# A change to a kernel

A Trainium2 kernel in raw Bass. Each change is traced through the code before it is run; then its result is given, and at the end why.

## The inputs

From the reference program:

~~~python
kernel_name = 'mk_gps_d1_gnn_r32_a1e355'
~~~

The reference program's inputs, by name, type and shape:

~~~text
x: float32 [3125, 256]
src: int32 [50000]
dst: int32 [50000]
edge_weight: float32 [50000]
L0_gnn_W: float32 [512, 256]
L0_gnn_b: float32 [256]
L0_mix_w_qkv: float32 [768, 256, 5]
L0_mix_bn_gamma: float32 [768]
L0_mix_bn_beta: float32 [768]
L0_mix_w_dw: float32 [768, 1, 5]
L0_mix_w_pw: float32 [768, 32, 1]
L0_mix_w_res: float32 [256, 512, 1]
L0_mix_b_res: float32 [256]
L0_ffn_Wr: float32 [256, 8]
L0_ffn_br: float32 [8]
L0_ffn_ln_g: float32 [8, 256]
L0_ffn_ln_b: float32 [8, 256]
L0_ffn_W1: float32 [8, 256, 1024]
L0_ffn_b1: float32 [8, 1024]
L0_ffn_W2: float32 [8, 1024, 256]
L0_ffn_b2: float32 [8, 256]
~~~

## The kernel

This version passes the check below. Parts that the changes do not touch are left out, as marked.

~~~python
from contextlib import ExitStack
import numpy as np
import concourse.bass as bass
from concourse import mybir
ALU = mybir.AluOpType
ACT = mybir.ActivationFunctionType
AX = mybir.AxisListType.X
F32 = mybir.dt.float32
BF16 = mybir.dt.bfloat16
F16 = mybir.dt.float16
I32 = mybir.dt.int32
I16 = mybir.dt.int16
ds = bass.ds
N, C, E = 3125, 256, 50000
T = 125
NT = N // T
EC = E // T
KC = 20
NK = EC // KC
GE = 32
NQ = GE
NF = 5
CODE = 0x3000
EG = 8
BG = 128 // GE
KG = (KC * T + 2 * NT * (GE - 1)) // GE
assert NK * KC == EC and KG <= 128
GM = (EC * T + NT * (GE - 1)) // GE
# ... lines 29 to 34 stand in the diff
RL = 3
BQ = 100
assert SB <= 2 * BQ and EU <= UP and UP % 12 == 0
SPARE = 2 * BQ * EG
MID = float(KG * GE // 2)
Q3 = 768
OC = Q3 // 128
NG = 16
TC = 500
NE, H = 8, 1024
TB = (2 * N + NE * 127) // 128
ZG = NE + 2
ZW = C + ZG
LA = [0, 3, 6, 9, 12, 13]
LN_ = 3
WIDE = 6
ROUND = 12582912.0
CEIL = 127.0 / 128 - 0.5 + 1.0 / 256
FLOOR = -0.5 + 1.0 / 256
SR = 8
YB = 5
AHEAD = 10
EARLY = 3
G0 = OC * 7
G1 = G0 + 9
GT = EU - 182
GH = 6
# ... lines 62 to 68 stand in the diff
    return (n - 1.0) / n - 0.5 + 0.5 / n
def down(n):
    return -0.5 + 0.5 / n
LN_EPS = 1e-5
MAXNORM = float(np.float32(1.0 - 1e-5))
REACH = float(np.arctanh(np.float64(MAXNORM)))
MIN_NORM = 1e-15
ATT_EPS = 1e-15
GR = 2 * RS
def need(eng, sem, count):
    if isinstance(count, int) and count <= 0:
        return
    eng.wait_ge(sem, count)
def over(eng, count, ring, body, ahead=0, peel=1):
    last = (count - ahead) // ring
    for t in range(min(peel * ring, count)):
        body(t, t % ring, t // ring)
    if last > peel:
        with eng.Fori(peel, last) as i:
            for s in range(ring):
                body(i * ring + s, s, i)
    for t in range(max(peel, last) * ring, count):
        body(t, t % ring, t // ring)
def tiles_to(k):
    return AHEAD + min((NT - AHEAD) * k // (NK - 1), NT - AHEAD)
def mark(seg):
    return G1 + (EU - GT - G1) * seg // SEG
def build(nc, io):
    with ExitStack() as ctx:
        def sb(name, shape, dt=F32):
            return ctx.enter_context(nc.sbuf_tensor(name, shape, dt))
        def sem(name):
            return ctx.enter_context(nc.semaphore(name))
        A = sb("arena_a", [128, OC * N])
        CC = sb("arena_c", [128, NT * C + 2 * N + GR * C])
        D = sb("arena_d", [128, 4 * H])
        ED = sb("arena_e", [128, 4 * H])
        X = sb("x", [128, NT, C])
# ... lines 107 to 114 left out
            def cut(n, dt=F32):
                a = area[:, at[0]:at[0] + n]
                at[0] += n
                return a if dt == F32 else a.bitcast(dt)
            return cut
        HC = A[:, :].rearrange("p (j n) -> p j n", j=OC)
        W1 = A[:, 0:NE * 2 * H].rearrange("p (e k h) -> p e k h", e=NE, k=2)
        b2s = A[:, NE * 2 * H:NE * 2 * H + NE * C].rearrange("p (e c) -> p e c", e=NE)
        ACC = CC[0:T, 2 * N:2 * N + NT * C].rearrange("p (t c) -> p t c", t=NT)
        S = CC[:, 0:2 * N]
        HT = S.rearrange("p (k n) -> p k n", k=2)
        R = CC[:, NT * C + 2 * N:]
        ring = R.rearrange("p (g c) -> p g c", g=GR)
        W2 = CC[:, 0:NE * 8 * C].rearrange("p (e k c) -> p e k c", e=NE, k=8)
        cut = cutter(small)
        iota, ident, ones = [cut(128) for _ in range(3)]
        pcol = cut(1)
        pcol2 = cut(1)
# ... lines 133 to 143 left out
         root) = [cut(NT)[0:T, :] for _ in range(18)]
        stats = cut(NT * 6)[0:T, :].rearrange("p (t k) -> p t k", t=NT)
        mean_, var_ = [cut(NT)[0:T, :] for _ in range(2)]
        prod = A[0:T, 0:NT * EC // 2].bitcast(F16).rearrange("p (t c k) -> p t c k", t=NT, c=KC)
        cut = cutter(A[:, NT * EC // 2:])
        same = cut((KC - 1) * EC // 2, BF16)[0:T, :].rearrange("p (s n) -> p s n", s=KC - 1)
        tile_c = cut(EC // 2, BF16)[0:T, :]
        pc = cut(EC)[0:T, :]
        e_q = cut(EC // 2, BF16)[0:T, :]
        member = A[0:T, NT * EC:NT * EC + NT * EC // 2].bitcast(BF16).rearrange("p (t c k) -> p t c k", t=NT, c=KC)
        cut = cutter(A)
        hotq = [cut(NQ * KC // 2, BF16)[0:T, :].rearrange("p (a q c) -> p a q c", q=NQ, c=2) for _ in range(2)]
        hotf = [cut(NF * NQ * KC // 2, BF16)[0:T, :].rearrange("p (a n c) -> p a n c", n=NF * NQ, c=2) for _ in range(2)]
        cut = cutter(A[:, 15000:])
        src_i, dst_i = [cut(EC, I32)[0:T, :] for _ in range(2)]
        w_e, src_f, tile_f, e1 = [cut(EC)[0:T, :] for _ in range(4)]
        zero = S[:, 3750:3750 + SPARE // BQ * GE * NF // 2]
        cut = cutter(A[:, 15000:])
        hotp = [cut(64 * KC, BF16)[0:T, :].rearrange("p (a n c) -> p a n c", n=128, c=4) for _ in range(2)]
        hb = [cut(C)[0:T, :] for _ in range(2)]
        ybuf = [cut(C)[0:T, :] for _ in range(2)] + [R[0:T, 2700 + C * s:2700 + C * s + C] for s in range(YB - 2)]
        cut = cutter(ED)
        field = cut(NF * EC // 2, BF16)[0:T, :].rearrange("p (f c) -> p f c", f=NF)
        iota_c = cut(128 * 4 // 2, BF16)[0:T, :].rearrange("p (n c) -> p n c", c=4)
        staged = cut(NK * GE * NF // 2)
        ebase = staged[0:T, 0:NT * NK // 2].bitcast(F16)
        stage = staged.bitcast(BF16).rearrange("p (k n) -> p k n", k=NK)
        didx = cut(NK, I32)
        keep_on = cut((NK - 1) * NT // 2 + 1, BF16)[:, 0:(NK - 1) * NT].rearrange("p (k t) -> p k t", t=NT)
        carry = [cut(GE * NF // 2, BF16)[0:NT, :] for _ in range(2)]
        gfirst_t = cut(NK)[0:NT, :]
        cut = cutter(ED[:, 3700:])
        trow, srow, nrow, orow = [cut(n, I32) for n in (UP // 4, UP // 3, UP // 3, NT)]
        cut = cutter(A[:, 5000:])
        kg = cut(2 * NT).rearrange("p (k t) -> p k t", k=2)
        rdiag = cut(2 * NT)[0:NT, :].rearrange("p (k t) -> p k t", k=2)
        rcol = cut(2)[0:NT, :]
        rlow = cut(NT)[0:NT, :]
# ... lines 182 to 188 stand in the diff
        iota_u, ubase, usb = [cut(UP) for _ in range(3)]
        ustep, ufrac, uneed = [cut(UP // 2, BF16)[0:NT, :] for _ in range(3)]
        usel = cut(UP, BF16).rearrange("p (q u) -> p q u", q=2)
        udiag = cut(4 * NT)[0:NT, :].rearrange("p (k t) -> p k t", k=4)
        ucol = cut(4)[0:NT, :]
        utile, uneed_f, upack = [cut(UP)[0:1, :] for _ in range(3)]
        place_hot = A[0:NT, 10000:10000 + NK * 64].bitcast(BF16).rearrange("p (k n) -> p k n", k=NK)
        cut = cutter(ED)
        recs_raw = cut(4 * 128 * NF // 2, BF16)[0:BQ, :].rearrange("p (q e f) -> p q e f", q=2, f=NF)
        wcols = cut(2 * UP)
        gix = cut(4 * BQ, I32)
        rowb = cut(UP, BF16)
        cut = cutter(ED)
        hot = [cut(T * 4, BF16).rearrange("p (n c) -> p n c", c=8) for _ in range(2)]
        cut = cutter(ED[:, 2656:])
        sel = [cut(T) for _ in range(SR)]
        cut = cutter(R)
        cut(2 * EC)
        gcmp = cut(NK * NT).rearrange("p (k t) -> p k t", k=NK)
        in_tile, in_chunk = [cut(NT * NK) for _ in range(2)]
        assert 2 * EC + 3 * NK * NT <= 2700
        cut = cutter(R[:, GR * C - 256:])
        ident_b, tri_b, ones_b = [cut(64, BF16) for _ in range(3)]
        ident_h = cut(64, F16)
        cut = cutter(R)
        pa, pb = [cut(EC)[0:T, :] for _ in range(2)]
        e_p = bn[0:T, 40:40 + EC // 2].bitcast(BF16)
        cut = cutter(D)
        ng, gcum, gcum2, gfirst, koff, delta = [cut(NT * NK) for _ in range(6)]
        tot_b = cut(NT * NK // 2, BF16)[0:T, :]
        dest, over_, spare, keep = [cut(NK) for _ in range(4)]
        dumped = cut(NK)
        ranked = cut(3 * NT).rearrange("p (k t) -> p k t", k=3)
        nblk, order = ranked[:, 0, :], ranked[:, 2, :]
        bcum = cut(NT)
        u4 = cut(4 * NT).rearrange("p (k t) -> p k t", k=4)
        ucum = cut(NT)
        cut = cutter(D)
# ... lines 227 to 231 left out
        cut = cutter(D)
        oT = [cut(500).rearrange("p (k n) -> p k n", k=4) for _ in range(2)]
        osq = cut(512)[0:T, :]
        cut = cutter(bn)
# ... lines 236 to 238 left out
        cut = cutter(S)
# ... lines 240 to 244 left out
        cut = cutter(D)
        zT = [cut(2 * T).rearrange("p (k n) -> p k n", k=2) for _ in range(2)]
        cut = cutter(D)
# ... lines 248 to 253 left out
        cut = cutter(D)
# ... lines 255 to 257 left out
        cut = cutter(node)
        xeT = [cut(2 * 128).rearrange("p (k n) -> p k n", k=2) for _ in range(2)]
        ysb = [cut(C) for _ in range(2)]
        cut = cutter(ED)
# ... lines 262 to 273 left out
        cut = cutter(bn)
# ... lines 275 to 281 left out
        ps = ctx.enter_context(nc.psum_tensor("ps", [128, 8, 512], F32))
# ... lines 283 to 291 left out
        dve_step, pool_step = sem("dve_step"), sem("pool_step")
# ... lines 293 to 296 left out
        mixed = sem("mixed")
# ... lines 298 to 308 left out
        landed, freed = sem("superblocks_landed"), sem("superblocks_free")
# ... lines 310 to 321 left out
        hot_ready, selm, g_mm, g_acc = sem("selection_hot"), sem("selection_ready"), sem("g_mm"), sem("g_acc")
# ... lines 323 to 330 left out
        w1_in, w2_in, b_in = sem("w1_in"), sem("w2_in"), sem("b_in")
# ... lines 332 to 340 left out
        def _(sp):
# ... lines 342 to 353 left out
            sp.dma_start(br[0:T, :], io["br"].partition_broadcast(T)).then_inc(ld_w, 16)
            sp.dma_start(b1T, io["b1T"]).then_inc(ld_w, 16)
            sp.dma_start(lng, io["ln_gT"].rearrange("(k p) e -> p k e", p=128)).then_inc(ld_w, 16)
            sp.dma_start(lnb, io["ln_bT"].rearrange("(k p) e -> p k e", p=128)).then_inc(ld_w, 16)
            y_t = io["y_d"].rearrange("(t p) c -> p t c", p=T)
            for t in range(NT):
                sp.wait_ge(y_ready, t + 1)
                sp.dma_start(y_t[:, t, :], ybuf[t % YB]).then_inc(y_out[t % YB], 16)
                if t == AHEAD + 4:
                    sp.wait_ge(u_steps, 1)
                    sp.wait_ge(e_dest, 1)
                    sp.dma_start(wq, io["w_qT"].rearrange("(k p) c -> p k c", p=128)).then_inc(ld_w, 16)
                    sp.dma_start(dw, io["w_dw"]).then_inc(ld_w, 16)
                    sp.dma_start(gamma, io["bn_gamma"]).then_inc(ld_w, 16)
                    sp.dma_start(beta, io["bn_beta"]).then_inc(ld_w, 16)
                    sp.dma_start(wres, io["w_resT"].rearrange("(k p) c -> p k c", p=128)).then_inc(ld_w, 16)
                    sp.dma_start(bres, io["b_res"].partition_broadcast(T)).then_inc(ld_w, 16)
            sp.wait_ge(e_scat, 16 * NK)
            sp.dma_start(recs_raw.rearrange("p q e f -> p q (e f)")[:, 0, :],
                         io["rec_d"][0:SPARE, :].rearrange("(q p g) n -> p q (g n)", q=2, p=BQ)[:, 0, :]).then_inc(recs_in, 16)
            sp.wait_ge(bd_zeroed, 1)
            for a in range(4):
                sp.dma_start(bd[32 * a:32 * a + 32, :, 32 * a:32 * a + 32],
                             io["w_pwT"].rearrange("k (j a c) -> k j a c", j=OC, a=4)[:, :, a, :]).then_inc(ld_bd, 16)
            def load_w2(e):
                sp.dma_start(W2[:, e, :, :], io["W2"][e]).then_inc(w2_in, 16)
            sp.wait_ge(u_rows, 1)
            left = {}
            for s in range(SB):
                d = s - (RS - RL)
                if d >= 0:
                    if d % 3 == 0:
                        packed = sp.value_load(nrow[0:1, d // 3:d // 3 + 1], min_val=0, max_val=2 ** 24 - 1)
                        for i in range(3):
                            left[d + i] = (packed >> 8 * i) & 255
                    sp.wait_ge(g_mm, sp.compute_val(left.pop(d) + 1))
                    sp.sem_inc(freed, 1)
                for b in range(2 * s, min(2 * s + 2, EB)):
# ... lines 392 to 399 stand in the diff
                t = 5 * u
# ... lines 401 to 411 stand in the diff
                load_w2(e)
            sp.dma_start(b2s, io["b2"].partition_broadcast(128)).then_inc(b_in, 16)
            out_t = io["out"][0:N, :].rearrange("(t p) c -> p t c", p=T)
            for u in range(5):
                t = 5 * u
                sp.dma_start(out_t[0:112, t:t + 5, :], X[0:112, t:t + 5, :]).then_inc(base_out, 16)
                sp.dma_start(out_t[112:T, t:t + 5, :], X[112:T, t:t + 5, :]).then_inc(base_out, 16)
        @block.gpsimd
        def _(pool):
            P = nc.gpsimd
            count = [0]
            def chain(ins):
                count[0] += 1
                ins.then_inc(pool_step, 1)
                pool.wait_ge(pool_step, count[0])
            P.iota(iota, [[1, 128]], base=0, channel_multiplier=0, allow_small_or_imprecise_dtypes=True).then_inc(pool_c, 1)
            P.iota(pcol, [[0, 1]], base=0, channel_multiplier=1, allow_small_or_imprecise_dtypes=True).then_inc(pool_c, 1)
            for mask, n in ((in_tile, NK), (in_chunk, NT)):
                m3 = mask.rearrange("p (a b) -> p a b", b=n)
                P.memset(m3[:, :, 0:1], 0.0).then_inc(pool_c, 1)
                P.memset(m3[:, :, 1:n], 1.0).then_inc(pool_c, 1)
            pool.wait_ge(ld_edges, 32)
            chain(P.tensor_copy(field[:, 2, :], w_e))
            chain(P.tensor_tensor(w_e, w_e, field[:, 2, :], ALU.subtract))
            chain(P.tensor_copy(field[:, 3, :], w_e))
            P.tensor_tensor(field[:, 4, :], w_e, field[:, 3, :], ALU.subtract).then_inc(e_field, 1)
            P.iota(pcol2, [[0, 1]], base=BQ, channel_multiplier=1, allow_small_or_imprecise_dtypes=True).then_inc(pool_c, 1)
            P.iota(spare, [[128, NK]], base=SPARE, channel_multiplier=1,
                   allow_small_or_imprecise_dtypes=True).then_inc(pool_c, 1)
            P.iota(iota_c, [[1, 128], [0, 4]], base=0, channel_multiplier=0, allow_small_or_imprecise_dtypes=True).then_inc(pool_c, 1)
            P.iota(iota_g, [[1, T], [0, 8]], base=0, channel_multiplier=0, allow_small_or_imprecise_dtypes=True).then_inc(pool_c, 1)
            P.memset(zero, 0.0).then_inc(zeroed, 1)
            pool.wait_ge(zeroed, 1)
            empty = zero.bitcast(I16).rearrange("p (b g e f) -> p b (g e) f", g=BG, e=GE, f=NF)
            for b in range(SPARE // BQ // BG):
                P.iota(empty[:, b, :, 0], [[1, 128]], base=CODE + 512 * b, channel_multiplier=0, allow_small_or_imprecise_dtypes=True).then_inc(zeroed, 1)
            kt = "p (k t) -> p k t"
            gfirst_k, gcum_k, koff_k, delta_k = [a.rearrange(kt, k=NK) for a in (gfirst, gcum, koff, delta)]
# ... lines 450 to 455 left out
            chain(P.tensor_tensor(spare, spare, places, ALU.subtract))
# ... lines 457 to 462 left out
            chain(P.tensor_tensor(delta_k, nblk.unsqueeze(1).to_broadcast([128, NK, NT]), step_k, ALU.subtract))
            P.tensor_copy(koff_k[:, :, 0:1], delta_k[:, :, 0:1])
            chain(P.tensor_tensor(koff_k[:, :, 1:NT], delta_k[:, :, 1:NT], delta_k[:, :, 0:NT - 1], ALU.subtract))
            chain(P.tensor_tensor(gcmp, gcmp, koff_k, ALU.mult))
            pool.sem_inc(e_offs, 1)
            P.iota(iota_u, [[1, UP]], base=0, channel_multiplier=0, allow_small_or_imprecise_dtypes=True).then_inc(pool_c, 1)
            for k in range(1, NK):
                P.tensor_scalar(place_hot[:, k, :], iota[0:NT, :], gfirst_t[:, k:k + 1], None, ALU.is_equal).then_inc(e_place, 1)
# ... lines 471 to 514 left out
        def _(pe):
# ... lines 516 to 581 left out
            nc.tensor.matmul(ps[:, 3, 0:UP], ones_b[0:NT, :], ustep, start=True, stop=True)
            nc.tensor.matmul(ps[:, 3, UP:2 * UP], ones_b[0:NT, :], ufrac, start=True, stop=True)
            nc.tensor.matmul(ps[:, 4, 0:UP], ones_b[0:NT, :], uneed, start=True, stop=True).then_inc(u_mm, 1)
# ... lines 585 to 595 left out
            for f in range(1, NF):
                for j in range(2):
                    for q in range(2):
                        mm = nc.tensor.matmul(ps[:, (1, 2, 5, 6)[f - 1], UP * j:UP * j + UP], recs_raw[:, q, 128 * j:128 * j + 128, f],
                                              usel[0:BQ, q, :], start=(q == 0), stop=(q == 1))
# ... lines 601 to 603 left out
            def sum_edges(u):
# ... lines 605 to 611 left out
                pe.wait_ge(landed, pe.compute_val(s + 1))
# ... lines 613 to 617 left out
                mm.then_inc(g_mm, 1)
# ... lines 619 to 692 left out
            for u in range(EU - GT, EU):
                sum_edges(u)
                if u == FIN:
# ... lines 696 to 704 left out
            for r in range(finished(EU - 5), NT):
                if r >= finished(EU - 3):
# ... lines 707 to 721 left out
            pe.wait_ge(w1_in, 16 * NE)
# ... lines 723 to 760 left out
        def _(act):
# ... lines 762 to 817 left out
            def select(b):
# ... lines 819 to 821 left out
                need(act, g_mm, (b - SR) // 2 + 1)
# ... lines 823 to 888 left out
                    sums_out(s)
                for b in range(2 * cut4[2], 2 * cut4[3]):
                    select(b + AH)
                if 2 <= s < NT + 2:
                    mix_copy(s - 2)
                for b in range(2 * cut4[3], 2 * cut4[4]):
                    select(b + AH)
                if s >= 3:
                    mix_store(s - 3)
            act.wait_ge(a_sq, NT)
            nc.scalar.activation(tmpa, o2, ACT.Sqrt).then_inc(row_out, 1)
            for t in range(NT):
                if t % 4 == 3:
                    for b in range(2 * (EU - GT + t // 4), 2 * (EU - GT + t // 4) + 2):
                        select(b + AH)
                act.wait_ge(ft_ready, t + 1)
                if t % 8 == 3:
                    act.dma_start(W2[:, t // 8, :, :], io["W2"][t // 8]).then_inc(w2_in, 16)
                need(act, f2_ready, t - 1)
                nc.scalar.activation(junk[t % 2].rearrange("p (q c) -> p q c", q=4), HC[0:T, 0:4, T * t:T * t + C // 4], ACT.Square,
                                     accum_out=f2[:, t:t + 1]).then_inc(f2_ready, 1)
            act.wait_ge(f2_ready, NT)
            nc.scalar.activation(tmpa, f2, ACT.Sqrt).then_inc(row_out, 1)
            act.wait_ge(row_in, 5)
            nc.scalar.activation(tmpb, tmpa, ACT.Tanh).then_inc(row_out, 1)
            def put_back(r):
                t = nc.s_assert_within(act.value_load(orow[0:1, r:r + 1], min_val=0, max_val=NT - 1), 0, NT - 1,
                                       skip_runtime_bounds_check_because="an order of the tiles")
                act.wait_ge(n_f, r + 1)
                nc.scalar.activation(X[0:T, ds(t, 1), :].rearrange("p a c -> p (a c)"), done_rows[r % 2], ACT.Copy).then_inc(n_x, 1)
            def turned(r):
                act.wait_ge(z_tr, r + 1)
                need(act, z_lg, r - 1)
                nc.scalar.activation(zT[r % 2], ps[:, r % 2, 0:256].rearrange("p (k n) -> p k n", k=2)[:, :, 0:T], ACT.Copy).then_inc(z_T, 1)
            for u in range(EU - GT + GH, EU):
                for b in range(2 * u, 2 * u + 2):
                    select(b + AH)
                for r in range(finished(u - 4), finished(u - 3)):
# ... lines 927 to 936 stand in the diff
                turned(r)
                if r >= finished(EU - 3):
                    put_back(r)
            act.wait_ge(row_in, 7)
            nc.scalar.activation(tmpb, tmpa, ACT.Sqrt).then_inc(row_out, 1)
            act.wait_ge(row_in, 8)
            nc.scalar.activation(e21, e21, ACT.Exp).then_inc(row_out, 1)
            for g in range(len(LA) - 1):
                n = LA[g + 1] - LA[g]
                act.wait_ge(l_hot, g + 1)
                nc.scalar.activation(owner[g % 2][:, 0:n, 1, :, :], owner[g % 2][:, 0:n, 0, :, :], ACT.Copy, scale=pone[0:T, :]).then_inc(l_own, 1)
            def gelu(b, s, r):
                need(act, m_g1, b + 1)
                need(act, m_gb, 3 * (b + 1))
                need(act, m_g2, b - 1)
                for j in range(8):
                    ins = nc.scalar.activation(gel[s % 2][:, 128 * j:128 * j + 128],
                                               psf[:, 1024 * (s % 2) + 128 * j:1024 * (s % 2) + 128 * j + 128], ACT.Gelu,
                                               bias=b1c[s % 2][:, j:j + 1])
                ins.then_inc(m_ge, 1)
                if not isinstance(b, int) or b >= 1:
                    y_copy(b - 1, (s + 3) % 4)
            def y_copy(b, s):
                need(act, m_g2, b + 1)
                need(act, m_wc, b + 1)
                need(act, added, 16 * (b - 1))
                nc.scalar.activation(ysb[s % 2], ps[:, 4 + s % 2, 0:C], ACT.Copy, scale=wcol[:, s:s + 1]).then_inc(m_y, 1)
            over(act, TB, 4, gelu)
            y_copy(TB - 1, (TB - 1) % 4)
        @block.vector
        def _(v):
            V = nc.vector
            count = [0]
            def chain(ins):
                count[0] += 1
                ins.then_inc(dve_step, 1)
                v.wait_ge(dve_step, count[0])
            V.memset(ones, 1.0)
# ... lines 975 to 979 left out
            V.tensor_scalar(ident_b, iota, pcol, None, ALU.is_equal)
            V.tensor_scalar(ident_h, iota, pcol, None, ALU.is_equal)
            V.tensor_scalar(ident, iota, pcol, None, ALU.is_equal)
# ... lines 983 to 987 left out
            for t in range(NT):
                hit = V.tensor_scalar(member[:, t, :, :].rearrange("p c k -> p (c k)"), tile_c, float(t), None, ALU.is_equal)
            hit.then_inc(e_mem, 1)
            V.memset(same[:, 0, 0:NK], 0.0)
            for d in range(1, KC):
                pair_ = V.tensor_tensor(same[:, d - 1, NK * d:EC], tile_c[:, NK * d:EC], tile_c[:, 0:EC - NK * d], ALU.is_equal)
            pair_.then_inc(e_pairs, 1)
            V.tensor_scalar(field[:, 1, :].bitcast(I16), src_i, float(CODE), None, ALU.add).then_inc(e_field, 1)
            v.wait_ge(ld_edges, 32)
            V.tensor_scalar(field[:, 0, :].bitcast(I16), dst_i, float(CODE), None, ALU.add).then_inc(e_field, 1)
# ... lines 998 to 1002 left out
            def layer_aggr():
                chain(V.tensor_tensor(tmpa, stats[:, :, 2], stats[:, :, 5], ALU.add))
                V.tensor_tensor(mean_, stats[:, :, 1], stats[:, :, 4], ALU.add)
                chain(V.tensor_tensor(tmpb, stats[:, :, 1], stats[:, :, 4], ALU.subtract))
# ... lines 1007 to 1019 left out
            V.scalar_tensor_tensor(tmpa, tmpa, float(C), rstd, ALU.mult, ALU.mult).then_inc(row_in, 1)
# ... lines 1021 to 1023 left out
            chain(V.tensor_tensor(delta, gcum2, ps[:, 2, 0:NT * NK], ALU.subtract))
# ... lines 1025 to 1039 left out
            chain(V.tensor_tensor(sq_s, sq_s, s1, ALU.subtract))
# ... lines 1041 to 1047 left out
            V.tensor_scalar(ng, gcum2, 1.0 / GE, up(GE), ALU.mult, ALU.add)
            chain(V.tensor_scalar(below, before_, 1.0 / GE, down(GE), ALU.mult, ALU.add))
            V.tensor_scalar(ng, ng, ROUND, -ROUND, ALU.add, ALU.add)
            chain(V.tensor_scalar(below, below, ROUND, -ROUND, ALU.add, ALU.add))
            chain(V.tensor_tensor(koff.rearrange("p (k t) -> p t k", k=NK), ng.rearrange(tk, t=NT), below.rearrange(tk, t=NT), ALU.subtract))
            chain(V.tensor_tensor_scan(gcum, in_chunk, koff, 0.0, ALU.mult, ALU.add))
            chain(V.tensor_tensor(gfirst, gcum, koff, ALU.subtract))
            chain(V.tensor_tensor(gcum2.rearrange(tk, t=NT), gfirst.rearrange("p (k t) -> p t k", k=NK), below.rearrange(tk, t=NT), ALU.subtract))
            chain(V.scalar_tensor_tensor(koff[0:T, :], gcum2[0:T, :], float(GE), before_[0:T, :], ALU.mult, ALU.add))
            chain(V.scalar_tensor_tensor(ebase, ps[0:T, 1, 0:NT * NK], -MID, koff[0:T, :], ALU.add, ALU.add))
            v.sem_inc(e_groups, 1)
            for u in range(5):
                V.tensor_tensor(prod[:, 5 * u:5 * u + 5, :, :], member[:, 5 * u:5 * u + 5, :, :],
                                ebase.rearrange(tk, t=NT)[:, 5 * u:5 * u + 5, :].unsqueeze(2).to_broadcast([T, 5, KC, NK]),
                                ALU.mult).then_inc(e_prod, 1)
            ng_t, below_t = ng.rearrange(tk, t=NT), below.rearrange(tk, t=NT)
            V.tensor_copy(kg[:, 1, :], ng_t[:, :, NK - 1])
            chain(V.scalar_tensor_tensor(kg[:, 0, :], ng_t[:, :, NK - 1], 32.0, iota[:, 0:NT], ALU.mult, ALU.add))
            keys, columns_ = kg[0:NT, 0, :], iota[0:NT, 0:NT]
            chain(V.tensor_tensor(rdiag, kg[0:NT, :, :], ident[0:NT, 0:NT].unsqueeze(1).to_broadcast([NT, 2, NT]), ALU.mult))
            chain(V.tensor_reduce(rcol, rdiag, AX, ALU.add))
            V.tensor_scalar(rrow[:, 0, :], keys, rcol[:, 0:1], rcol[:, 1:2], ALU.is_gt, ALU.mult)
            chain(V.tensor_scalar(rlow, keys, rcol[:, 0:1], None, ALU.is_lt))
            chain(V.tensor_reduce(rankc, rlow, AX, ALU.add))
            V.tensor_scalar(rrow[:, 1, :], columns_, rankc, rcol[:, 1:2], ALU.is_equal, ALU.mult)
            V.tensor_scalar(rrow[:, 2, :], columns_, rankc, pcol[0:NT, :], ALU.is_equal, ALU.mult).then_inc(e_rank, 1)
            chain(V.tensor_tensor(ng_t[:, :, 0:NK - 1], ng_t[:, :, 0:NK - 1], below_t[:, :, 1:NK], ALU.subtract))
            last_k = below[:, 0:(NK - 1) * NT].rearrange("p (k t) -> p k t", t=NT)
            chain(V.tensor_tensor(last_k, gcum_k[:, 0:NK - 1, :], ng.rearrange("p (t k) -> p k t", t=NT)[:, 0:NK - 1, :], ALU.mult))
            chain(V.tensor_scalar(keep_on, last_k, -1.0, pcol, ALU.add, ALU.is_equal))
            V.tensor_reduce(dumped[:, 0:NK - 1], keep_on, AX, ALU.add)
            own = in_chunk[0:NT, :].rearrange("p (k t) -> p k t", k=NK)
            chain(V.tensor_tensor(own, gfirst_k[0:NT, :, :], ident[0:NT, 0:NT].unsqueeze(1).to_broadcast([NT, NK, NT]), ALU.mult))
            chain(V.tensor_reduce(gfirst_t, own, AX, ALU.add))
            v.sem_inc(e_part, 1)
            def slots(lo, hi):
                cols = slice(KC * lo, KC * hi)
                chain(V.tensor_scalar(pa.rearrange("p (k c) -> p k c", k=NK)[:, lo:hi, :],
                                      ps[0:T, 3, 0:EC].rearrange("p (c k) -> p k c", c=KC)[:, lo:hi, :], MID, None, ALU.add))
                chain(V.tensor_scalar(pb[:, cols], pa[:, cols], 1.0 / GE, down(GE), ALU.mult, ALU.add))
                chain(V.tensor_scalar(e_p[:, cols], pb[:, cols], ROUND, -ROUND, ALU.add, ALU.add))
                chain(V.scalar_tensor_tensor(e_q[:, cols], e_p[:, cols], -float(GE), pa[:, cols], ALU.mult, ALU.add))
            def unit_steps():
                first, odd, whole, step = [u4[:, i, :] for i in range(4)]
                V.tensor_copy(orow[0:1, :], order[0:1, :])
# ... lines 1093 to 1105 stand in the diff
                V.tensor_scalar(ustep, iota_u[0:NT, :], ucol[:, 0:1], ucol[:, 3:4], ALU.is_ge, ALU.mult)
                V.tensor_scalar(ufrac, iota_u[0:NT, :], ucol[:, 0:1], ucol[:, 1:2], ALU.is_ge, ALU.mult)
                chain(V.tensor_scalar(uneed, iota_u[0:NT, :], ucol[:, 2:3], ucol[:, 1:2], ALU.is_ge, ALU.mult))
                v.sem_inc(u_steps, 1)
# ... lines 1110 to 1121 stand in the diff
                    chain(V.scalar_tensor_tensor(pk, a[:, :, 2], 256.0, a[:, :, 1], ALU.mult, ALU.add))
                    chain(V.scalar_tensor_tensor(out[0:1, :], pk, 256.0, a[:, :, 0], ALU.mult, ALU.add))
                by4 = utile.rearrange("p (a d) -> p a d", d=4)
                pk = upack[:, 0:UP // 4]
                chain(V.scalar_tensor_tensor(pk, by4[:, :, 3], 32.0, by4[:, :, 2], ALU.mult, ALU.add))
                chain(V.scalar_tensor_tensor(pk, pk, 32.0, by4[:, :, 1], ALU.mult, ALU.add))
                chain(V.scalar_tensor_tensor(trow[0:1, :], pk, 32.0, by4[:, :, 0], ALU.mult, ALU.add))
                v.sem_inc(u_rows, 1)
            v.wait_ge(e_slot, 1)
            v.wait_ge(e_field, 3)
            v.wait_ge(pool_c, 10)
            slots(0, 2)
            v.wait_ge(e_ranked, 1)
            chain(V.tensor_copy(ranked.rearrange("p k t -> p (k t)"), ps[:, 1, 0:3 * NT]))
            v.sem_inc(e_small, 1)
            for k in range(NK):
                cols = slice(KC * k, KC * k + KC)
                h = k % 2
                need(v, e_mm, k - 1)
                V.tensor_tensor(hotp[h], e_p[:, cols].rearrange("p (a c) -> p a c", c=4).unsqueeze(2).to_broadcast([T, KC // 4, 128, 4]),
                                iota_c.unsqueeze(1).to_broadcast([T, KC // 4, 128, 4]), ALU.is_equal)
                two = [T, KC // 2, NQ, 2]
                chain(V.tensor_tensor(hotq[h], e_q[:, cols].rearrange("p (a c) -> p a c", c=2).unsqueeze(2).to_broadcast(two),
                                      iota_c[:, 0:NQ, 0:2].unsqueeze(1).to_broadcast(two), ALU.is_equal))
                for f in range(NF):
                    last = V.tensor_tensor(hotf[h][:, :, NQ * f:NQ * f + NQ, :], hotq[h],
                                           field[:, f, cols].rearrange("p (a c) -> p a c", c=2).unsqueeze(2).to_broadcast(two), ALU.mult)
                last.then_inc(e_hot, 1)
                if k == 1:
                    slots(2, NK)
                    v.sem_inc(e_read, 1)
                    v.wait_ge(e_offs, 1)
                    chain(V.tensor_reduce(dest, gcmp, AX, ALU.add))
                    chain(V.tensor_tensor(dest, dest, keep, ALU.mult))
                    V.tensor_tensor(didx, dest, spare, ALU.add).then_inc(e_dest, 1)
                if k == 2:
                    unit_steps()
            unit_rows()
# ... lines 1160 to 1166 stand in the diff
            bias(0, HB)
            v.wait_ge(e_tr, 1)
            gix4 = gix.rearrange("p (q n) -> p q n", q=4)
            V.tensor_scalar(gix4, psf[:, 0:256].bitcast(I16).rearrange("p (q n) -> p q n", q=4)[:, :, 0:BQ], -float(CODE), 0.0,
                            ALU.add, ALU.max).then_inc(gix_ready, 1)
            v.wait_ge(e_tr, 2)
            by_unit = "p (u j) -> p j u"
            w2_, row2 = wcols.rearrange(by_unit, j=2), rowb.rearrange(by_unit, j=2)
            row_codes = ps[:, 1, 0:2 * UP].bitcast(I16).rearrange("p (j u h) -> p j u h", j=2, h=2)[:, :, :, 1]
            parts = [ps[:, k, 0:2 * UP].rearrange("p (j u) -> p j u", j=2) for k in (2, 5, 6)]
            V.tensor_tensor(row2, row_codes, ubase.unsqueeze(1).to_broadcast([128, 2, UP]), ALU.subtract)
            chain(V.tensor_copy(w2_, parts[0]))
            chain(V.tensor_tensor(w2_, w2_, parts[1], ALU.add))
            chain(V.tensor_tensor(w2_, w2_, parts[2], ALU.add))
            v.wait_ge(gix_ready, 1)
            v.sem_inc(e_rec, 3)
            def hots(n):
                if 8 * n >= EN:
                    return
                need(v, selm, min(8 * (n - 1), EN))
                V.tensor_tensor(hot[n % 2], rowb[:, 8 * n:8 * n + 8].unsqueeze(1).to_broadcast([128, T, 8]), iota_g,
                                ALU.is_equal).then_inc(hot_ready, 1)
            hots(0)
            hots(1)
            bias(HB, NT)
            v.wait_ge(acc_init, 2)
            rows = {}
            def digits(u):
                if u % 4 or u >= EU:
                    return
                packed = v.value_load(trow[0:1, u // 4:u // 4 + 1], min_val=0, max_val=32 ** 4 - 1)
                for i in range(min(4, EU - u)):
                    rows[u + i] = v.compute_val((packed >> 5 * i) & 31)
            def add_sums(u):
                if u == 0:
                    digits(0)
                t = nc.s_assert_within(rows.pop(u), 0, NT - 1,
# ... lines 1204 to 1206 left out
                v.wait_ge(g_mm, u + 1)
# ... lines 1208 to 1237 left out
            V.tensor_tensor(bnb, beta, bnb, ALU.subtract).then_inc(bn_ready, 1)
# ... lines 1239 to 1298 left out
            for t in range(NT):
                f = HC[0:T, 0:4, T * t:T * t + C // 4]
                V.scalar_tensor_tensor(f, f, cc_[:, t:t + 1], bres4, ALU.mult, ALU.add).then_inc(ft_ready, 1)
                if t % 4 == 3:
                    add_sums(EU - GT + t // 4)
            done = EU - GT + GH
            v.wait_ge(row_out, 6)
            V.tensor_scalar(tmpa, tmpa, MIN_NORM, None, ALU.max).then_inc(row_in, 1)
            add_sums(done)
            v.wait_ge(row_out, 7)
            v.wait_ge(row_in, 5)
            chain(V.reciprocal(tmpa, tmpa))
            chain(V.tensor_scalar(tmpb, tmpb, MAXNORM, None, ALU.min))
            chain(V.tensor_tensor(tmpb, tmpb, tmpa, ALU.mult))
            v.wait_ge(ft_ready, NT)
            X4 = X[0:T, :, :].rearrange("p t (q c) -> p t q c", q=4)
            for t in range(NT):
                V.scalar_tensor_tensor(X4[:, t, :, :], HC[0:T, 0:4, T * t:T * t + C // 4], tmpb[:, t:t + 1], X4[:, t, :, :],
                                       ALU.mult, ALU.add).then_inc(mix_added, 1)
                if t % 4 == 3:
                    add_sums(done + 1 + t // 4)
            v.wait_ge(mix_added, NT)
            v.sem_inc(mixed, 1)
            def finish_rows(r):
                t = nc.s_assert_within(v.value_load(orow[0:1, r:r + 1], min_val=0, max_val=NT - 1), 0, NT - 1,
                                       skip_runtime_bounds_check_because="an order of the tiles")
                rows_, sums = [a[0:T, ds(t, 1), :].rearrange("p a c -> p (a c)") for a in (X, ACC)]
                v.wait_ge(g_acc, settled(r) + 1)
                need(v, z_tr, r - 1)
                need(v, n_x, r - 1)
                need(v, n_v, r - 1)
                V.scalar_tensor_tensor(done_rows[r % 2], sums, 0.0, rows_, ALU.max, ALU.add).then_inc(n_f, 1)
            def row_stats(r):
                t = nc.s_assert_within(v.value_load(orow[0:1, r:r + 1], min_val=0, max_val=NT - 1), 0, NT - 1,
                                       skip_runtime_bounds_check_because="an order of the tiles")
                v.wait_ge(n_f, r + 1)
                V.bn_stats(stats[:, ds(t, 1), :].rearrange("p a k -> p (a k)"), done_rows[r % 2]).then_inc(n_v, 1)
            for u in range(done + 1 + GH, EU):
                add_sums(u)
                for r in range(finished(u - 1), finished(u)):
                    if r >= 1:
                        row_stats(r - 1)
                    finish_rows(r)
            row_stats(NT - 1)
            v.wait_ge(n_v, NT)
            layer_aggr()
            V.tensor_scalar(tmpa, var_, LN_EPS, None, ALU.add).then_inc(row_in, 1)
            V.tensor_scalar(late, iota[0:T, 0:T], pcol[0:T, :], None, ALU.is_le)
            V.tensor_copy(iota_4, iota[0:T, :].unsqueeze(2).to_broadcast([T, 128, 4]))
            V.memset(slot_p, 0.0)
            V.memset(slot_q, 0.0)
            V.memset(wrap, 1.0)
            chain(V.memset(tile_b, 0.0))
            V.memset(wrap.rearrange("p (e t) -> p e t", e=NE)[:, :, 0:1], 0.0)
            V.tensor_copy(tile_b[:, 0:2 * NT].rearrange("p (t c) -> p t c", c=2), iota[0:T, 0:NT].unsqueeze(2).to_broadcast([T, NT, 2]))
            V.tensor_scalar(emin, iota[0:T, 0:NE], -100.0, None, ALU.add)
            V.tensor_scalar(pone, pcol, 1.0, None, ALU.add)
            chain(V.tensor_scalar(ppad, pcol, float(N + 1), None, ALU.add))
            v.wait_ge(row_out, 8)
            chain(V.reciprocal(rstd, tmpb))
            chain(V.tensor_tensor(tmpa, var_, rstd, ALU.mult))
            chain(V.tensor_tensor(tmpa, tmpa, rstd, ALU.mult))
            V.tensor_scalar(tmpa, tmpa, LN_EPS, None, ALU.add).then_inc(row_in, 1)
            lift = [T, NT, NE]
            part = logit0.rearrange("p (t e) -> p t e", t=NT)
            v.wait_ge(z_lg, 1)
            v.wait_ge(selm, EN)
            v.wait_ge(g_mm, EU)
            chain(V.tensor_tensor(part, mean_.unsqueeze(2).to_broadcast(lift),
                                  ps[0:T, 3, 0:NE].unsqueeze(1).to_broadcast(lift), ALU.mult))
            chain(V.tensor_tensor(part, part, rstd.unsqueeze(2).to_broadcast(lift), ALU.mult))
            chain(V.tensor_tensor(part, br[0:T, :].unsqueeze(1).to_broadcast(lift), part, ALU.subtract))
            v.wait_ge(z_lg, NT)
            chain(V.tensor_tensor(lg, ps[0:T, 5, 0:NT * NE].rearrange("p (t e) -> p t e", t=NT), rstd.unsqueeze(2).to_broadcast(lift), ALU.mult))
            chain(V.tensor_tensor(lg, lg, part, ALU.add))
            eidx = iota[0:T, 0:NE].unsqueeze(1).to_broadcast(lift)
            eneg = emin.unsqueeze(1).to_broadcast(lift)
            def best(values, m, idx, hot):
                chain(V.tensor_reduce(m, values, AX, ALU.max))
                chain(V.tensor_tensor(t1, values, m.unsqueeze(2).to_broadcast(lift), ALU.is_equal))
                chain(V.scalar_tensor_tensor(t1, t1, -100.0, eidx, ALU.mult, ALU.add))
                chain(V.tensor_reduce(idx, t1, AX, ALU.min))
                chain(V.tensor_tensor(hot, eneg, idx.unsqueeze(2).to_broadcast(lift), ALU.is_equal))
            best(lg, m1, i1, oh1)
            chain(V.scalar_tensor_tensor(cand, oh1, -3e38, lg, ALU.mult, ALU.add))
            best(cand, m2, i2, oh2)
            V.tensor_tensor(msum_b.rearrange("p (e t) -> p t e", e=NE), oh1, oh2, ALU.add).then_inc(routed, 1)
            V.tensor_tensor(e21, m2, m1, ALU.subtract).then_inc(row_in, 1)
# ... lines 1387 to 1397 left out
            V.tensor_tensor(pos, cs, ps[0:T, 0, 0:200], ALU.subtract)
            chain(V.tensor_tensor(adj8, bend, bexp, ALU.subtract))
# ... lines 1400 to 1411 left out
            def slot_lists(g):
                need(v, l_mm, g - 1)
                sp_, n = columns(slot_p, g)
                V.tensor_tensor(lists[g % 2][:, 0:n, :, :], sp_.to_broadcast([T, n, 128, 4]),
                                iota_4.unsqueeze(1).to_broadcast([T, n, 128, 4]), ALU.is_equal)
                sq_, n = columns(slot_q, g)
                V.tensor_tensor(owner[g % 2][:, 0:n, 0, :, :], sq_.to_broadcast([T, n, TB, 4]),
                                iota_4[:, 0:TB, :].unsqueeze(1).to_broadcast([T, n, TB, 4]), ALU.is_equal).then_inc(l_hot, 1)
# ... lines 1420 to 1444 left out
            chain(V.scalar_tensor_tensor(lcol, ps[:, 2, TB:2 * TB], float(T), ocol, ALU.mult, ALU.add))
            chain(V.tensor_scalar(ocol, ocol, 0.0, ppad, ALU.is_equal, ALU.mult))
            V.tensor_scalar(fetch, lcol, -1.0, 0.0, ALU.add, ALU.max)
            V.scalar_tensor_tensor(home, lcol, -1.0, ocol, ALU.add, ALU.add).then_inc(l_idx, 1)
            def expert_in(b, s, first=False):
# ... lines 1450 to 1455 left out
                V.tensor_copy(W1b[h], W1[:, ds(e, 1), :, :].rearrange("p e k h -> p (e k) h")).then_inc(m_w1, 1)
# ... lines 1457 to 1459 left out
                if first:
# ... lines 1461 to 1478 left out
            v.wait_ge(w1_in, 16 * NE)
            expert_in(0, 0, first=True)
# ... lines 1481 to 1492 left out
INPUTS = ["x", "src", "dst", "edge_weight", "gnn_W", "gnn_b", "w_qT", "bn_gamma", "bn_beta", "w_dw", "w_pwT",
          "w_resT", "b_res", "Wr", "br", "ln_gT", "ln_bT", "W1", "b1T", "W2", "b2"]
def kernel(x, src, dst, edge_weight, L0_gnn_W, L0_gnn_b, L0_mix_w_qkv, L0_mix_bn_gamma, L0_mix_bn_beta,
# ... lines 1496 to 1507 left out
    arrays, io = {}, {}
# ... lines 1509 to 1511 left out
        io[name] = nc.dram_tensor("in_" + name, a.shape, mybir.dt.from_np(a.dtype), kind="ExternalInput").ap()
    io["out"] = nc.dram_tensor("out", (N + 128, C), F32, kind="ExternalOutput").ap()
    io["y_d"] = nc.dram_tensor("y_d", (N, C), F32, kind="Internal").ap()
    io["rec_d"] = nc.dram_tensor("rec_d", (SPARE + NK * 128, GE * NF), BF16, kind="Internal").ap()
# ... lines 1516 to 1518 left out
~~~

## The check

Each version is built for the chip and then run in the instruction-level simulator with its race detector on. The run must end, and the outputs must be finite and agree with the reference within bounds. A version can fail by a data race, a semaphore race, a deadlock, NaN or inf, wrong values, a read of memory that it has not written, or a refusal by the build. The simulator fills memory that was never written with NaN and refuses most reads of bytes that still belong to an earlier tile. The race detector takes semaphore waits and drains, with what follows from them, as order. Queue order serves between TensorE's matmuls and transposes, except in the row-tile case below; on another engine it does not order a compute instruction's write after an earlier compute instruction's read, whatever the distance. It also counts as data races, when nothing orders them, two engines on one PSUM bank and 32-partition quadrant, reads included; two matmuls from different row tiles of one tiling mode into one bank and quadrant; and two Pool instructions in which different Q7 cores both read or both write the same 16 partitions, the cores being counted from each operand's start partition. A wait on an engine's compute instruction covers its earlier compute instructions. Most reads of SBUF or PSUM bytes last written under another tensor's name are refused, padding included.

## Change 1, to the kernel above

~~~diff
--- before.py
+++ after.py
@@ -29,6 +29,7 @@
 EB = -(-GM // BG)
 SB = -(-GM // EG)
 EU = SB + NT - 1
+LEAST = -(-E // GE)
 EN = 2 * EU
 UP = 228
 RS = 8
@@ -62,7 +63,7 @@
 SEG = NT + 3
 FIN = EU - GT + 15
 def settled(r):
-    return min((r + 1) * GM // NT // EG + r, EU - 1)
+    return EU - 1 - (NT - 1 - r) * LEAST // (NT * EG)
 def finished(u):
     return sum(1 for r in range(NT) if max(settled(r), FIN + r) <= u)
 def up(n):
@@ -182,7 +183,7 @@
         rankc = cut(1)[0:NT, :]
         rsum = cut(3 * NT // 2 + 1, F16)[0:NT, 0:3 * NT]
         rrow = rsum.rearrange("p (k t) -> p k t", k=3)
-        base0, order0 = [cut(1) for _ in range(2)]
+        base0, order0, idle = [cut(1) for _ in range(3)]
         done_rows = [node[0:T, C * s:C * s + C] for s in (2, 3)]
         ones_h = A[:, 18584:18648].bitcast(F16)
         cut = cutter(A[:, 11500:])
@@ -392,8 +393,7 @@
                     sp.wait_ge(gth[b % GR], 16 * (b // GR + 1))
                 sp.sem_inc(landed, 1)
             sp.wait_ge(mixed, 1)
-            sp.wait_ge(g_mm, EU)
-            for e in range(2, NE):
+            for e in range(NE):
                 sp.dma_start(W1[:, e, :, :], io["W1"][e]).then_inc(w1_in, 16)
             z_t = io["z_d"].rearrange("(t p) c -> p t c", p=T)
             for u in range(5):
@@ -401,11 +401,11 @@
                 sp.wait_ge(n_x, NT)
                 sp.dma_start(z_t[0:112, t:t + 5, 0:C], X[0:112, t:t + 5, :]).then_inc(z_out, 16)
                 sp.dma_start(z_t[112:T, t:t + 5, 0:C], X[112:T, t:t + 5, :]).then_inc(z_out, 16)
-            for e in (7, 3, 4):
-                load_w2(e)
             sp.wait_ge(g_ready, 1)
             sp.dma_start(z_t[0:112, :, C:ZW], gates[0:112, :, :]).then_inc(g_out, 16)
             sp.dma_start(z_t[112:T, :, C:ZW], gates[112:T, :, :]).then_inc(g_out, 16)
+            for e in (3, 4, 7):
+                load_w2(e)
             sp.wait_ge(xs_in[0], 16)
             sp.wait_ge(xs_in[1], 16)
             for e in (5, 6):
@@ -927,10 +927,6 @@
                     turned(r)
                 for r in range(finished(u - 3), finished(u - 2)):
                     put_back(r)
-                if u == FIN + 4 or u == FIN + 12:
-                    e = 0 if u == FIN + 4 else 1
-                    act.wait_ge(mixed, 1)
-                    act.dma_start(W1[:, e, :, :], io["W1"][e]).then_inc(w1_in, 16)
             act.wait_ge(row_in, 6)
             nc.scalar.activation(tmpb, tmpa, ACT.Sqrt).then_inc(row_out, 1)
             for r in range(finished(EU - 4), NT):
@@ -1093,13 +1089,15 @@
                 V.tensor_copy(order0, order[:, 0:1])
                 V.tensor_scalar(base0, order[:, 0:1], float(T), float(CODE), ALU.mult, ALU.add)
                 V.tensor_tensor(step[:, 0:NT - 1], order[:, 1:NT], order[:, 0:NT - 1], ALU.subtract)
-                V.tensor_scalar(step[:, NT - 1:NT], order[:, NT - 1:NT], -1.0, float(NT), ALU.mult, ALU.add)
+                V.memset(step[:, NT - 1:NT], 0.0)
                 chain(V.tensor_tensor_scan(bcum, ranked[:, 1, :], ranked[:, 1, :], 0.0, ALU.add, ALU.max))
                 chain(V.tensor_scalar(whole, bcum, 1.0 / EG, down(EG), ALU.mult, ALU.add))
                 chain(V.tensor_scalar(whole, whole, ROUND, -ROUND, ALU.add, ALU.add))
                 chain(V.scalar_tensor_tensor(odd, whole, float(EG), bcum, ALU.mult, ALU.is_lt))
                 chain(V.tensor_tensor_scan(ucum, odd, odd, 0.0, ALU.add, ALU.max))
                 chain(V.tensor_tensor(first, whole, ucum, ALU.add))
+                chain(V.tensor_scalar(idle, first[:, NT - 1:NT], -1.0, float(EU), ALU.mult, ALU.add))
+                chain(V.tensor_scalar(first, first, idle, None, ALU.add))
                 chain(V.tensor_tensor(udiag, u4[0:NT, :, :], ident[0:NT, 0:NT].unsqueeze(1).to_broadcast([NT, 4, NT]), ALU.mult))
                 chain(V.tensor_reduce(ucol, udiag, AX, ALU.add))
                 v.wait_ge(pool_c, 11)
@@ -1110,12 +1108,13 @@
             def unit_rows():
                 v.wait_ge(u_mm, 1)
                 V.tensor_scalar(ubase, ps[:, 3, 0:UP], float(T), base0, ALU.mult, ALU.add)
-                V.tensor_scalar(utile, ps[0:1, 3, 0:UP], order0[0:1, :], NT - 1.0, ALU.add, ALU.min)
-                V.tensor_tensor(uneed_f, iota_u[0:1, :], ps[0:1, 4, 0:UP], ALU.add)
-                chain(V.tensor_tensor(usb, iota_u, ps[:, 3, UP:2 * UP], ALU.subtract))
-                chain(V.tensor_scalar(usb, usb, SB - 1.0, None, ALU.min))
+                V.tensor_scalar(utile, ps[0:1, 3, 0:UP], order0[0:1, :], None, ALU.add)
+                V.scalar_tensor_tensor(uneed_f, iota_u[0:1, :], idle[0:1, :], ps[0:1, 4, 0:UP], ALU.add, ALU.add)
+                chain(V.scalar_tensor_tensor(usb, iota_u, idle, ps[:, 3, UP:2 * UP], ALU.subtract, ALU.subtract))
                 V.tensor_scalar(usel[:, 0, :], usb, pcol, None, ALU.is_equal)
-                V.tensor_scalar(usel[:, 1, :], usb, pcol2, None, ALU.is_equal)
+                V.tensor_scalar(uneed_f, uneed_f, EU - 1.0, None, ALU.min)
+                chain(V.tensor_scalar(usel[:, 1, :], usb, pcol2, None, ALU.is_equal))
+                chain(V.tensor_scalar(usb[0:1, :], usb[0:1, :], 0.0, SB - 1.0, ALU.max, ALU.min))
                 by3 = [a[0:1, :].rearrange("p (a d) -> p a d", d=3) for a in (usb, uneed_f)]
                 for a, out in zip(by3, (srow, nrow)):
                     pk = upack[:, 0:UP // 3]
@@ -1160,7 +1159,7 @@
             v.wait_ge(ld_g, 48)
             v.wait_ge(acc_ready, NT)
             v.wait_ge(e_scat, 16 * NK)
-            HB = NT // 2
+            HB = NT // 3
             def bias(lo, hi):
                 V.tensor_tensor(ACC[:, lo:hi, :], ACC[:, lo:hi, :], bg[0:T, :].unsqueeze(1).to_broadcast([T, hi - lo, C]),
                                 ALU.add).then_inc(acc_init, 1)
~~~

### Trace

1. The hunks in order.
 - LEAST = ceil(50000/32) = 1563 is added.
 - `settled(r)` gets a new formula; it feeds `finished` and the `g_acc` wait.
 - `idle`, a [128,1] column, is cut in arena A beside `base0` and `order0`.
 - SP drops `sp.wait_ge(g_mm, EU)` and loads all eight W1 slices.
 - W2 slices 7, 3, 4 move behind the gate stores.
 - ACT loses its two W1 loads and a `mixed` wait.
 - `unit_steps` zeroes the last step and shifts `first` by `idle`.
 - `unit_rows` changes `utile`, `uneed_f`, `usb` and the clamps.
 - `HB` goes from 12 to 8.

2. Constants. GM = (50000 + 775)//32 = 1586, SB = 199, EU = 223, GT = 41, FIN = 197, and `done` = 188. UP = 228 is divisible by 12. All packed bytes must stay below 256: EU-1 = 222 and SB-1 = 198 do. `utile` needs five bits.

3. Unit arithmetic. `bcum` is the inclusive group count, `whole` its floor by 8, `odd` marks an unaligned end, and `first = whole + ucum` is the first unit after tile r. Example: bcum 5 gives whole 0, odd 1, first 1. At the last tile, first is at most 223: if the end is odd, whole ≤ 198 and ucum ≤ 25; if aligned, ucum ≤ 24. So `idle = EU - first[24]` is at least 0. Adding it makes the last real unit 222 and puts the idle units at 0..idle-1.

4. Is `first` shifted before every use that needs it? `ucol[:,0]` comes from `udiag` after the chained add, so `ustep` and `ufrac` use shifted boundaries. `ucol[:,2]` is `whole`, a superblock number, used only by `uneed`, and rightly unshifted. The in-place add reads `idle` after a chained write, and the next instruction waits again. The memset of `step[:, NT-1:NT]` is disjoint from the tensor_tensor on columns 0..23, and several chained waits precede `udiag`.

5. Idle unit u = 0 with idle = 10, say. `usb` = 0 - 10 - 0 = -10. `usel` compares against 0.. and 100.. and is all zero. The PE products are then zero: `wcols` = 0 and the row code is 0, less `ubase` = order0*125 + 12288, a large negative number that never equals 0..124. The selection is zero. Row 0 is clamped to 0 only afterwards, so PE waits for `landed` of 1 and reads superblock 0, which holds gathered finite rows. `utile` is order[0], and zero is added to that tile.

6. Middle and last. At u = idle, usb = 0, the first real superblock. After an odd boundary, usb drops by one, so the shared superblock is read twice. At u = 222 usb is the last real superblock. For u from 223 to 227 the last step is 0, so `utile` stays order[24], within 0..24. The removed `min` is covered by that memset.

7. Does the clamp of `usb[0:1,:]` race with its readers? `usel[:,0]` and the `uneed_f` min are issued before the chained `usel[:,1]`, whose wait covers earlier instructions. The clamp starts after that wait and is chained itself before the packing. `uneed_f` is first written before the chained `usb`, so the min reads landed data. Closed by those two chains.

8. Release of superblocks. For d, the last reading unit is d + idle + number of odd ends at or before it, which is `uneed_f`. For the final odd end this gives EU, cut to 222. SP asks for `g_mm` ≥ value + 1, at most 223. The largest d is 198 - 5 = 193, while at least ceil(1563/8) = 196 superblocks are real, so each such d is read by a real unit. PE at superblock s needs only superblock s-5 released, whose last unit is earlier. No cycle shows there. The Pool gathers are in lines left out.

9. Is `settled` still an upper bound? `rlow` counts smaller keys, so tiles go in ascending size. The tiles after r hold at least (24-r)/25 of at least 1563 groups, hence at least (24-r)*1563//200 units. Their units end at 222, so tile r ends no later than `settled(r)`: 35 for r = 0, 129 for 12, 215 for 23, 222 for 24. Idle units that add to tile order[0] come before that tile's last real unit, so 35 covers them too.

10. `finished` takes max(settled, 197+r). For r = 23 this is 220, for r = 24 it is 222. The old values gave the same maxima, so every loop has the same trips, finished(196) = 0 and finished(222) = 25. `finish_rows` is issued after `add_sums(u)` with u ≥ settled, so its `g_acc` wait does not block on a later instruction of its own queue.

11. Operands. Each scalar_tensor_tensor has one PSUM tensor, one SBUF tensor and an SBUF pointer, all starting in partition 0. `idle` sits near A column 5168, next to `base0`. `hotq` and `hotf` end at 3840, `ubase` starts beyond 11500. `idle` is last read in `unit_rows`, where `base0` is read too. It is written in `unit_steps`, on all 128 partitions, before any read.

12. W1 without the `g_mm` wait. W1 covers A columns 0..16383. The late edge sums read `sel` (ED) and the ring (in CC), neither in A. HC's last printed reads are the X additions, covered by `v.wait_ge(mix_added, NT)` before `mixed`; ACT's squares precede `row_out` 6, which DVE has waited for. `ones_h` at 18584 is outside. PE's earlier reads of HC feed `ft_ready` values, though those lines are left out. `w1_in` still reaches 16*NE = 128.

13. W2 slice 7 occupies CC 14336..16383, inside the ring; slices 3 and 4 lie mostly over ACC. They are now issued later, still after `n_x` = NT; `finish_rows` waits `g_acc` up to 223, so all ring reads are done. The later position only adds order. A consumer of `w2_in` ahead of `g_ready` would hang, but no printed line shows one.

14. `HB` = 8: bias covers 0..7, then 8..24, a full cover; DVE waits `acc_init` of 2 before adding.

15. The riskiest new accesses are the W1 loads of slices 2..7 over old HC while edge sums still run; `v.wait_ge(mix_added, NT)` before `mixed` closes them. The shift arithmetic and its bound agree. What remains is risk in lines left out. The forecast is a pass.

Verdict before the run: it passes the check (chance of passing: 80 in 100).

### Result

The version failed with a data race.

~~~text
RaceCondition: Single-core race (core 0)
WRITE(arena_e) without proper synchronization with prior op READ(arena_e) that updates gathered10 to 400, but this WRITE only waited on gathered10 >= 384.
Prior Instruction I-4320 :  PL DMACopy out=[dt.float32@arena_c_set+15210:[[16746, 128], [1, 256]]] in=[dt.float32@y_d_set:[[256, 3125], [1, 256]], dt.int32@arena_e_set+2033:[[4096, 128], [1, 1]], R[Pool_last_index_4318]] queue=qPoolDynamic mode=Copy oob_is_err=True cce_op=AluOpType.bypass single_packet=False ant_dge_precooked=False  update:S[gathered10]+=16
Current Instruction I-25415 : DVE TensorTensor out=[dt.float32@arena_e_set+2024:[[4096, 1], [1, 448]]] in=[dt.float32@small_set:[[1500, 1], [1, 56], [0, 8]], dt.float32@arena_e_set+2008:[[4096, 1], [0, 56], [1, 8]]] op=AluOpType.is_ge  update:S[dve_step]++1
~~~

## Trying a fix

The DVE write covers `arena_e` columns 2024..2471. `gix` starts at 1280 + 456 = 1736, so the Pool gather's index column 2033 is entry 297 of `gix`, inside that write. A completion of 400 on `gathered10` is the slot's 25th use, block 16*24 + 10 = 394, superblock 197; 384 is block 378, superblock 189. SP waits for every gather and raises `landed` to `SB` = 199, but DVE learnt this only through PE and `g_mm`. Formerly trailing idle units were clamped to superblock 198, so `g_mm` of `EU` implied all gathers. The hunk that adds `idle` to `first` puts idle units first, clamped to 0; superblocks past the real end are gathered but never waited for by PE. DVE therefore needs `landed` at `SB` where it takes over `arena_e`, beside its `g_mm` wait.

~~~diff
--- before.py
+++ after.py
@@ -1363,4 +1363,5 @@
             v.wait_ge(z_lg, 1)
             v.wait_ge(selm, EN)
+            v.wait_ge(landed, SB)
             v.wait_ge(g_mm, EU)
             chain(V.tensor_tensor(part, mean_.unsqueeze(2).to_broadcast(lift),
~~~

SP reaches `landed` of 199 only after its waits on all 397 gathers, so the DVE writes that follow come after every read of `gix`. No cycle shows: DVE has issued all `add_sums` by then, and SP needs `g_mm` of at most 223 to finish its releases. SP's own W1 and W2 loads already follow the same gather waits. A left-out engine that reuses `arena_e` on another path, or a later hidden fault, remains possible but less likely. Chance of passing: 85 in 100.

The patched version passed the check.

The pass bears out that the wait restores the missing order; the patched version was not run on a chip. It cures the fault and keeps the change whole, at the price of holding later DVE lines, even those clear of `gix`, until the last gather. The wait stands after the writes of `late`, `iota_4`, `slot_p` and others whose cuts are left out; that none of them races with a gather's read of `gix` rests on the passing run, not on printed lines.

"so `g_mm` of `EU` implied all gathers" is too strong: the clamp at superblock 198 was only an upper bound. With 25 odd ends and at least one trailing idle unit the last unit read 197, and superblock 198 was not implied.

## Why change 1 failed

The Trainium skill's DMA page makes the full completion count the proof that a DMA has landed; in this kernel DVE needs that proof, itself or through a chain of waits, before it reuses the gathers' indices. Before the change u = 222 gave the chain: at most 25 odd ends left `usb` at 197 or more, so PE's `landed` wait covered superblock 197. The order is truly absent on a chip too; whether a gather could lag so far is not run.

The trace in hindsight. Steps 5 and 6 found the facts: idle units wait for `landed` of 1, and "At u = 222 usb is the last real superblock". Step 8 even counted that at least 196 superblocks are real, against SB = 199. No step asked who, besides SP, still waits for the superblocks that no unit reads.

Step 13 took `g_acc` up to 223 to mean "all ring reads are done". That holds for PE's reads, and its W2 loads are clear of the gathers too, because SP issues them after its own waits on every gather. It says nothing of Pool's last gathers to DVE, which had no such wait and overwrites the `gix` that they read. Step 12 asked only whether arena A was free, and step 15 named its W1 loads as the riskiest accesses, though the race is in arena E.

The printed `cutter(ED)` for `gix`, SP's loop over all `SB`, and the trailing units' `landed` waits would have shown the loss. The exact overwriting line is left out, but reuse of ED after the edge phase is visible in the later `cutter(ED)`.

To carry over. When padding work moves from the end to the front of a loop, list the waits that the trailing padding performed, and check that every transfer nobody consumes any longer is still waited for, by the reusing engine or through a chain of waits that reaches it, before its index buffer or its destination is reused.
